# A change to a kernel

A Trainium2 kernel in raw Bass. Each change is traced through the code before it is run; then its result is given, and at the end why.

## The inputs

From the reference program:

~~~python
kernel_name = 'mk_prb_d1_jaxref_r4_2a484f'
_drawn_inputs = setup_inputs
def setup_inputs(seed: int=0):
    np.random.seed(seed)
    _w = jnp.asarray
    def _L0_attn_setup():
        import jax, jax.numpy as jnp
        import numpy as np
        N_HEADS = 16
        D_MODEL = 256
        SEQ_LEN = 512
        BATCH = 4
        key = jax.random.key(seed)
        k1, k2, k3 = jax.random.split(key, 3)
        std = 1.0 / np.sqrt(D_MODEL)
        x = jax.random.normal(k1, (BATCH, SEQ_LEN, D_MODEL), dtype=jnp.float32)
        w_qkv = std * jax.random.normal(k2, (D_MODEL, 3 * D_MODEL), dtype=jnp.float32)
        w_o = std * jax.random.normal(k3, (D_MODEL, D_MODEL), dtype=jnp.float32)
        return {'x': x, 'w_qkv': w_qkv, 'w_o': w_o}
    _L0_attn_in = _L0_attn_setup()
    def _L0_ffn_setup():
        import jax, jax.numpy as jnp
        import numpy as np
        B, T, C, E, K, CAP, H = (8, 512, 256, 8, 2, 1024, 1024)
        key = jax.random.key(seed)
        ks = jax.random.split(key, 6)
        s = 0.02
        return {'x': jax.random.normal(ks[0], (B, T, C), jnp.float32), 'rw1': s * jax.random.normal(ks[1], (C, H), jnp.float32), 'rb1': jnp.zeros((H,), jnp.float32), 'rw2': s * jax.random.normal(ks[2], (H, E), jnp.float32), 'rb2': jnp.zeros((E,), jnp.float32), 'ew1': s * jax.random.normal(ks[3], (E, C, H), jnp.float32), 'eb1': jnp.zeros((E, H), jnp.float32), 'ew2': s * jax.random.normal(ks[4], (E, H, C), jnp.float32), 'eb2': jnp.zeros((E, C), jnp.float32)}
    _L0_ffn_in = _L0_ffn_setup()
    _d = {'L0_attn_x': _L0_attn_in['x'], 'L0_attn_w_qkv': _L0_attn_in['w_qkv'], 'L0_attn_w_o': _L0_attn_in['w_o'], 'L0_ffn_rw1': _L0_ffn_in['rw1'], 'L0_ffn_rb1': _L0_ffn_in['rb1'], 'L0_ffn_rw2': _L0_ffn_in['rw2'], 'L0_ffn_rb2': _L0_ffn_in['rb2'], 'L0_ffn_ew1': _L0_ffn_in['ew1'], 'L0_ffn_eb1': _L0_ffn_in['eb1'], 'L0_ffn_ew2': _L0_ffn_in['ew2'], 'L0_ffn_eb2': _L0_ffn_in['eb2']}
    _x0 = _d['L0_attn_x']
    _d['L0_attn_x'] = jax.random.normal(jax.random.fold_in(jax.random.key(seed), 1), (8, 1024, 256), dtype=_x0.dtype)
    del _x0
    return _d
def setup_inputs(seed=0):
    import zlib
    import numpy as np
    out = dict(_drawn_inputs(seed))
    spreads = {'L0_ffn_rb1': (0.0, 0.1),
     'L0_ffn_rb2': (0.0, 0.1),
     'L0_ffn_eb1': (0.0, 0.423),
     'L0_ffn_eb2': (0.0, 0.1)}
    factors = {}
    for name, (base, spread) in spreads.items():
        noise = np.random.default_rng([zlib.crc32(name.encode()), seed]).standard_normal(out[name].shape)
        drawn = base * np.exp(spread * noise) if base else spread * noise
        out[name] = jnp.asarray(drawn.astype(out[name].dtype))
    for name, factor in factors.items():
        out[name] = (out[name] * factor).astype(out[name].dtype)
    return out
~~~

## The kernel

This version passes the check below. Parts that the changes do not touch are left out, as marked.

~~~python
from contextlib import ExitStack
import concourse.bass as bass
from concourse import mybir
F32 = mybir.dt.float32
F32R = mybir.dt.float32r
BF16 = mybir.dt.bfloat16
U32 = mybir.dt.uint32
I32 = mybir.dt.int32
ALU = mybir.AluOpType
ACT = mybir.ActivationFunctionType
AX = mybir.AxisListType.X
P = 128
BIG = 1.0e30
LOWEST = -3.4028234663852886e38
EPS = 1e-5
PARTS = 3
TERMS_Q = (0, 0, 0, 1, 1, 2)
TERMS_K = (0, 1, 2, 0, 1, 0)
def layer_kernel(nc, x, w_qkv, w_o, rw1, rb1, rw2, rb2, ew1, eb1, ew2, eb2, out):
    B, T, C = x.shape
    N = B * T
    H = rw1.shape[1]
    E = rw2.shape[1]
    CAP = 1024
    NH, DH = 16, 16
    KC = C // P
    MH = H // P
    BLK = 512
    TB = BLK // P
    HG = 4
    NG = NH // HG
    U = B * NG
    KT = T // P
    NT = len(TERMS_Q)
    KR = NT * DH
    ROW = 272
    TOKC, PVC = C, C + 4
    CH = 256
    assert (C, H, E, T, B) == (256, 1024, 8, 1024, 8) and N // BLK == 2 * B
    spare = nc.dram_tensor("spare", (P, C), F32).ap()
    disp = nc.dram_tensor("disp", (E * CAP, ROW), F32).ap()
    qkd = nc.dram_tensor("qk_parts", (B, 2, PARTS, 2, C, 512), BF16).ap()
    vhd = nc.dram_tensor("v_ones", (B, NG, P, KT, HG * 32), F32).ap()
    outf = out.rearrange("b t d -> (b t) d")
    ctx = ExitStack()
    with ctx:
        def sb(name, shape, dt=F32, stack=ctx):
            return stack.enter_context(nc.sbuf_tensor(name, shape, dt))
        def sem(name):
            return ctx.enter_context(nc.semaphore(name))
        ident = sb("ident", [P, P])
        causal = sb("causal", [P, 512], BF16)
        before = sb("before", [P, P], BF16)
        onesb = sb("onesb", [P, P], BF16)
        sum4 = sb("sum4", [P, E])
        woh = sb("woh", [P, KC, C], F32R)
        wol = sb("wol", [P, KC, C], F32R)
        biasT = sb("biasT", [P, 9 * MH])
        RB = 8 * MH
        phase = sem("phase")
        qs = [sb(f"qs{i}", [P, 2, HG, 512], BF16) for i in range(2)]
        ks = [sb(f"ks{i}", [P, 2, HG, 512], BF16) for i in range(4)]
# ... lines 63 to 69 left out
        banks = [ctx.enter_context(nc.psum_tensor(f"bank{i}", [P, 512], F32)) for i in range(8)]
        p1 = ExitStack()
        stage = sb("stage", [P, KC, H], stack=p1)
        wqs = sb("wqs", [P, KC, 3 * C], stack=p1)
        wos = sb("wos", [P, KC, C], stack=p1)
        brow = sb("brow", [9 * MH, P], stack=p1)
        rw1h = sb("rw1h", [P, KC, H], F32R, p1)
        rw1l = sb("rw1l", [P, KC, H], F32R, p1)
        wqh = sb("wqh", [P, KC, 3 * C], F32R, p1)
        wql = sb("wql", [P, KC, 3 * C], F32R, p1)
        rw2p = sb("rw2p", [P, MH, 32], F32, p1)
        rb2b = sb("rb2b", [P, E], F32, p1)
        fill = sb("fill", [P, 8, ROW], F32, p1)
        xb = [sb(f"xb{i}", [P, TB, C], F32, p1) for i in range(2)]
        xn = [sb(f"xn{i}", [P, TB, ROW], F32, p1) for i in range(2)]
# ... lines 85 to 90 left out
        vst = sb("vst", [P, TB, NH, 32], F32, p1)
# ... lines 92 to 98 left out
        one = {n: sb(n, [P, TB], F32, p1) for n in
               ("top0", "top1", "f0", "f1", "gap", "egap", "den2", "w0", "w1", "tokf")}
        m8 = sb("m8", [P, TB, E], BF16, p1)
        msum = sb("msum", [P, E], F32, p1)
        carry = sb("carry", [P, E], BF16, p1)
# ... lines 104 to 133 left out
        s_load = sem("small_loads")
        s_rw1 = sem("rw1_loaded")
        s_wq = sem("wqkv_loaded")
        s_outx = sem("out_holds_x")
        s_fill = sem("disp_filled")
        c_pool = sem("constants_by_pool")
        sum4_step = sem("sum4_step")
        k_ones = sem("ones_rows_of_k")
        c_dve = sem("constants_by_dve")
        c_bias = sem("bias_transposed")
        x_ready = [sem(f"x_ready{i}") for i in range(2)]
        var_ready = sem("variance_ready")
        rstd_ready = sem("rstd_ready")
        ln_done = sem("ln_done")
# ... lines 148 to 167 left out
        scat = [sem(f"scattered{i}") for i in range(2)]
# ... lines 169 to 209 left out
        bL, bR = banks[6], banks[7]
        GA, GD = 6, 8
        def g_end(g):
            if g < 8:
                return ("A", g // 2) if g % 2 == 0 else ("D", g // 2)
            return ("A", 4 + g - 8) if g < 10 else ("D", 4 + g - 10)
        def g_value(n, g):
            if g < 0:
                n, g = n - 1, g + 14
            who, k = g_end(g)
            return (g_act, (n + 2) * GA + k + 1) if who == "A" else (g_dve, (n + 2) * GD + k + 1)
        WO_AT = [["W0"], ["W1", "W2"], ["W3"], []]
        USES = []
# ... lines 223 to 226 left out
        FU = len(USES)
        FA = sum(e == "A" for _, _, e in USES)
        FD = FU - FA
        USE = {(g, k): n for n, (g, k, _) in enumerate(USES)}
        assert FU % 2 == 0
        def f_end(b, n):
            if n < 0:
                b, n = b - 1, n + FU
            who = USES[n][2]
            k = sum(USES[i][2] == who for i in range(n))
            return (f_act, (b + 1) * FA + k + 1) if who == "A" else (f_dve, (b + 1) * FD + k + 1)
        def f_full(b, g, k):
            return b * FU + USE[(g, k)] + 1
# ... lines 240 to 243 left out
        def f_bank(g, k):
            return ringF[USE[(g, k)] % 2]
        ADDS = [(g, k) for g, k, _ in USES if k[0] in "SW"]
        ADD = {gk: n for n, gk in enumerate(ADDS)}
        NA = len(ADDS)
        def add_done(b, n):
            return 16 + b * NA * 16 + 16 * (n + 1)
        STEP2 = [(0, k) for k in range(4)] + [(1, k) for k in range(8)]
        STEP1 = [(q, 0) for q in range(4)] + [(4, 0), (4, 1), (5, 0), (6, 0), (7, 1), (7, 0), (6, 1), (5, 1)]
        NS = 12
        DIAG = [s for s, (c, kt) in enumerate(STEP2) if P * kt >= 512 * c]
        APART = 1000
        WORK = {"T": 4, "M": 1, "H": 12, "S": 24, "W": 12}
        def widths(slot):
            s, j = slot // HG, slot % HG
            qt, kc = STEP1[s]
            n2 = [512 * (c_ + 1) - max(P * k_, 512 * c_) for c_, k_ in STEP2]
            return n2[s], 512 if kc < qt // 4 else P * (qt % 4 + 1), n2[s - 1] if s and j == HG - 1 else 0
        ATT0, ATT1 = 20, 4
        M_AT = {"M1": 1, "M0": 25}
# ... lines 264 to 300 left out
        SCHEDULE = [schedule(g) for g in range(NG)]
        def slices(g, slot):
            return SCHEDULE[g][0][slot]
        def after(g, slot, kinds, lag):
            return [k for k, z in SCHEDULE[g][1].items() if k[0] in kinds and slot == z + lag]
        def unended(g, kinds, lag):
            return [k for k, z in SCHEDULE[g][1].items() if k[0] in kinds and NS * HG <= z + lag]
        def att_value(b, gg, c):
            return 4 + 4 * b + {(0, 0): 2, (0, 1): 3, (1, 0): 4, (1, 1): 5}[gg, c]
        def next_blk(i, p):
            return (1, i) if p == 0 else (0, i + 1)
        block = ctx.enter_context(nc.Block())
        @block.sync
        def _(sp):
            for i in range(4):
                sp.sem_inc(q_stored[i], 16)
            sp.sem_inc(v_stored, 16)
            x_blk = x.rearrange("b (c t p) d -> (b c) p t d", t=TB, p=P)
            def load_x(blk, p):
                sp.dma_start(xb[p][:, :, :], x_blk[blk, :, :, :]).then_inc(x_ready[p], 16)
            load_x(0, 0)
            sp.dma_start(stage[:, :, :], rw1.rearrange("(k p) n -> p k n", p=P)).then_inc(s_rw1, 16)
            sp.dma_start(wqs[:, :, :], w_qkv.rearrange("(k p) n -> p k n", p=P)).then_inc(s_wq, 16)
            sp.dma_start(brow[0:8 * MH, :], eb1.rearrange("e (m p) -> (e m) p", p=P)).then_inc(s_load, 16)
            sp.dma_start(brow[8 * MH:9 * MH, :], rb1.rearrange("(m p) -> m p", p=P)).then_inc(s_load, 16)
            sp.dma_start(rb2b[:, :], rb2.rearrange("(a e) -> a e", a=1).to_broadcast([P, E])).then_inc(s_load, 16)
            sp.wait_ge(c_dve, 1)
            sp.dma_start(rw2p[:, :, 0:E], rw2.rearrange("(m p) e -> p m e", p=P)).then_inc(s_load, 16)
            sp.dma_start(wos[:, :, :], w_o.rearrange("(k p) n -> p k n", p=P)).then_inc(s_load, 16)
            for i in range(2):
                sp.wait_ge(scat[i], 16)
            sp.wait_ge(c_pool, 2)
            for a in range(E):
                sp.dma_start(disp[a * CAP:(a + 1) * CAP, :].rearrange("(n p) r -> p n r", p=P),
                             fill[:, :, :]).then_inc(s_fill, 16)
            def load_stack(dst, which, terms, b, g, ready):
                for t, part in enumerate(terms):
                    sp.dma_start(dst[DH * t:DH * (t + 1), :, :, :].rearrange("r c j t -> r c (j t)"),
                                 qkd[b, which, part, :, HG * DH * g:HG * DH * (g + 1), :]
                                 .rearrange("c (d j) t -> d c (j t)", d=DH)).then_inc(ready, 16)
            def load_v(b, g, buf):
                sp.dma_start(vh[buf][:, :, :, :], vhd[b, g, :, :, :]).then_inc(v_ready[buf], 16)
            def load_disp(c, buf):
                sp.dma_start(xd[buf][:, :, :], disp.rearrange("(c s p) r -> c p s r", s=2, p=P)[c, :, :, :]
                             ).then_inc(xd_ready[buf], 16)
            def load_w1(e):
                sp.dma_start(wstage[:, :].rearrange("p (k n) -> p k n", k=KC),
                             ew1.rearrange("e (k p) n -> e p k n", p=P)[e, :, :, :]).then_inc(w1_ld, 16)
            def load_w2(e):
                sp.dma_start(wstage[:, :].rearrange("p (m n) -> p m n", m=MH),
                             ew2.rearrange("e (m p) n -> e p m n", p=P)[e, :, :, :]).then_inc(w2_ld, 16)
            def loads(i, p):
                n = 2 * i + p
                q, iq = next_blk(i, p)
                sp.wait_ge(ln_done, n + 1)
                load_x((n + 1) % (2 * B), q)
                if p == 0:
                    sp.dma_start(out[i, :, :], x[i, :, :]).then_inc(s_outx, 16)
            def stores(i, p):
                n = 2 * i + p
                s, v = g_value(n, 9)
                sp.wait_ge(s, v)
                for g in range(NG):
                    sp.dma_start(vhd[i, g, :, TB * p:TB * (p + 1), :],
                                 vst[:, :, HG * g:HG * (g + 1), :].rearrange("p t j e -> p t (j e)")
                                 ).then_inc(v_stored, 16)
                for k in range(4):
                    sp.wait_ge(split_done, 4 + 4 * n + k + 1)
                    sp.dma_start(qkd[i, k // 2, :, p, P * (k % 2):P * (k % 2 + 1), :]
                                 .rearrange("a r t -> r a t"), qst[k][:, :, :]).then_inc(q_stored[k], 16)
# ... lines 371 to 386 left out
            for k in range(4):
                sp.wait_ge(q_stored[k], 16 + 16 * 2 * B)
            sp.wait_ge(v_stored, 16 + 16 * 4 * 2 * B)
            sp.wait_ge(x_ready[0], 16 * (B + 1))
            sp.wait_ge(s_outx, 16 * B)
            for i in range(2):
                sp.wait_ge(scat[i], 16 + 128 * B)
            sp.sem_inc(phase, 1)
            sp.wait_ge(phase, 5)
            def store_max(u, h, g):
                sp.wait_ge(mp_ready, 1 + 2 * u + h + 1)
                for r in range(PARTS):
                    sp.dma_start(qs[g][KR + r:KR + r + 1, h, :, :]
                                 .rearrange("a j (t q) -> a (j t) q", q=P),
                                 mparts[h][:, r, :]).then_inc(m_rows[h], 16)
            def pack(b, g, c):
                u = NG * b + g
                sp.wait_ge(att_done, 2 + 2 * u + c + 1)
                sp.sem_inc(sp_passed, 1)
                sp.wait_ge(att_split, att_value(b - 1, g // 2, c))
                for j in range(HG):
                    row = DH * (HG * (g % 2) + j)
                    sp.dma_start(attc[row:row + DH, g // 2, 512 * c:512 * (c + 1)], att[c][32 * j:32 * j + DH, :]
                                 ).then_inc(att_moved[c], 16)
# ... lines 411 to 445 left out
            for i in range(4):
                sp.wait_ge(qk_ready[i], 192 * (B + (1 if i < 2 else 0)))
            sp.wait_ge(v_ready[0], 16 * (2 * B + 1))
            sp.wait_ge(xd_ready[0], 16 * (2 * B + 1))
# ... lines 450 to 453 left out
        @block.gpsimd
        def _(pool):
            pool.sem_inc(split_done, 4)
            fi = fill[:, :, :].bitcast(I32)
            nc.gpsimd.memset(fill[:, :, :], 0.0).then_inc(c_pool, 1)
            pool.wait_ge(c_pool, 1)
            nc.gpsimd.iota(fi[:, :, TOKC:TOKC + 1], pattern=[[0, 8], [0, 1]], base=N, channel_multiplier=1
                           ).then_inc(c_pool, 1)
            nc.gpsimd.memset(ident[:, :], 0.0)
            nc.gpsimd.memset(causal[:, :], 0.0)
            nc.gpsimd.memset(before[:, :], 1.0)
# ... lines 465 to 470 left out
                           allow_small_or_imprecise_dtypes=True)
            nc.gpsimd.iota(one["tokf"][:, :], pattern=[[P, TB]], base=0, channel_multiplier=1,
                           allow_small_or_imprecise_dtypes=True).then_inc(c_pool, 1)
            pool.wait_ge(c_pool, 3)
            nc.gpsimd.affine_select(out=ident[:, :], in_=ident[:, :], compare_op=ALU.not_equal, fill=1.0, base=0,
                                    pattern=[[-1, P]], channel_multiplier=1)
            nc.gpsimd.affine_select(out=causal[:, 512 - P:512], in_=causal[:, 512 - P:512], compare_op=ALU.is_ge,
# ... lines 478 to 480 left out
            for j in range(4):
                nc.gpsimd.affine_select(out=sum4[:, :], in_=sum4[:, :], compare_op=ALU.not_equal, fill=1.0,
                                        base=-32 * j, pattern=[[-1, E]], channel_multiplier=1).then_inc(sum4_step, 1)
                pool.wait_ge(sum4_step, j + 1)
            pool.sem_inc(c_pool, 1)
            pool.wait_ge(c_pool, 4)
            def inverse_deviation(n):
                pool.wait_ge(var_ready, n + 1)
                nc.gpsimd.tensor_tensor(rstd[:, :], veps[:, :], minus_half[:, :], ALU.pow).then_inc(rstd_ready, 1)
            for a, (lo, hi) in zip((scat[0], scat[1], added), ((0, 32), (32, 64), (64, 128))):
                pool.dma_start(spare[lo:hi, :], fill[lo:hi, 0, 0:C]).then_inc(a, 16)
            inverse_deviation(0)
            for i in range(4):
                o = nc.gpsimd.memset(ks[i][:, :, :, :], 1.0)
            o.then_inc(k_ones, 1)
            pool.wait_ge(s_fill, 16 * E)
            def settled():
                pool.sem_inc(pool_passed, 1)
            with pool.Fori(0, B) as i:
                for p in range(2):
                    n = 2 * i + p
                    inverse_deviation(n + 1)
                    for k in range(4):
                        pool.wait_ge(b2_done, 4 * n + k + 1)
                        nc.gpsimd.tensor_tensor(qst[k][:, 2, :], res[k][:, :], qst[k][:, 1, :],
                                                ALU.subtract).then_inc(split_done, 1)
                    pool.wait_ge(slot_ready, n + 1)
                    settled()
                    for k in range(2):
                        for t in range(TB):
                            nc.gpsimd.indirect_dma_start(
                                out=disp, out_offset=bass.IndirectOffsetOnAxis(
                                    ap=slots[p][:, TB * k + t:TB * k + t + 1], axis=0),
                                in_=xn[p][:, t, :], in_offset=None,
                                bounds_check=E * CAP - 1, oob_is_err=False).then_inc(scat[p], 16)
            for i in range(2):
                pool.wait_ge(scat[i], 16 + 128 * B)
            pool.wait_ge(added, 16)
            pool.drain().then_inc(phase, 1)
            pool.wait_ge(phase, 5)
            pool.sem_inc(h_split, 2)
            def low_w(e, i, hi_sem, done, wh, wl):
                pool.wait_ge(hi_sem, 4 * e + i + 1)
                q = slice(512 * i, 512 * (i + 1))
                nc.gpsimd.tensor_tensor(wl[:, q], wstage[:, q], wh[:, q].bitcast(F32), ALU.subtract).then_inc(done, 1)
            def mask(u, s):
                pool.wait_ge(exp_done, 2 + 48 * u + 4 * s + 4)
                settled()
                nc.gpsimd.affine_select(out=pt[s % 2][:, :, 0:P], in_=pt[s % 2][:, :, 0:P], compare_op=ALU.is_ge,
                                        fill=0.0, base=0, pattern=[[0, HG], [1, P]], channel_multiplier=-1
                                        ).then_inc(masked, 1)
            def low_att(b, gg, c):
                pool.wait_ge(att_hi, att_value(b, gg, c) - 4)
                q = slice(512 * c, 512 * (c + 1))
                nc.gpsimd.tensor_tensor(attl[:, gg, q], attc[:, gg, q], atth[:, gg, q].bitcast(F32), ALU.subtract
                                        ).then_inc(att_split, 1)
            def add_wo(b, r, prev):
                pool.wait_ge(added, prev)
                settled()
                pool.dma_start(outf.rearrange("(b k t p) c -> b k p t c", k=4, t=2, p=P)[b, r, :, :, :],
                               wob[r % 2][:, :, :], accum_op=ALU.add).then_inc(added, 16)
            def part(b, g, k):
                u = NG * b + g
                if k[0] == "H":
                    r = int(k[1])
                    pool.wait_ge(h_hi, 4 * u + r + 1)
                    nc.gpsimd.tensor_tensor(hl[:, 2 * r:2 * r + 2, :], hf[r % 2][:, :, :],
                                            hh[:, 2 * r:2 * r + 2, :].bitcast(F32), ALU.subtract).then_inc(h_split, 1)
                if k[0] == "S":
                    pool.wait_ge(added, add_done(b, ADD[(g, k)] - 1))
# ... lines 551 to 617 left out
        def _(act):
            act.sem_inc(g_act, 2 * GA)
            def high(k, n, q):
                act.wait_ge(xT_ready, n + 1)
                nc.scalar.activation(xTh[q][:, k, :], bT[k][:, :], ACT.Copy).then_inc(hi_done, 1)
            act.wait_ge(c_bias, 2)
            act.wait_ge(c_dve, 2)
            for k in range(KC):
                high(k, 0, 0)
            with act.Fori(0, B) as i:
                for p in range(2):
                    n = 2 * i + p
                    q, iq = next_blk(i, p)
# ... lines 631 to 635 left out
                    for k in range(2):
                        act.wait_ge(g_ready, 14 * n + 8 + k + 1)
                        nc.scalar.activation(vst[:, 2 * k:2 * k + 2, :, 0:DH],
                                             ringG[(14 * p + 8 + k) % 4][:, :].rearrange("p (t h d) -> p t h d", t=2, d=DH),
                                             ACT.Copy).then_inc(g_act, 1)
                    def second(k):
                        s, v = g_value(n, 10 + k)
                        act.wait_ge(s, v)
                        nc.scalar.activation(qst[k][:, 1, :], res[k][:, :], ACT.Copy).then_inc(b2_done, 1)
                    for k in range(4):
                        if k == 2:
# ... lines 647 to 662 left out
            RS = 1.0 / float(C) ** 0.5
            def exps(u, s, j):
                c, kt = STEP2[s]
                nq = 512 * (c + 1) - max(P * kt, 512 * c)
                if j == 0:
                    act.wait_ge(av_done, NS * u + s + 1)
                act.wait_ge(s2_ready, 48 * u + 4 * s + j + 1)
                nc.scalar.activation(pt[s % 2][:, j, 0:nq], bS2[j % 2][:, 0:nq], ACT.Exp, scale=RS
                                     ).then_inc(exp_done, 1)
            def high_chunk(bank):
                nc.scalar.activation(dTh[:, :, :], bank[:, :].rearrange("p (k n) -> p k n", k=KC), ACT.Copy
                                     ).then_inc(dhi_done, 1)
            def part(b, g, k):
# ... lines 676 to 688 left out
                if k[0] == "W":
# ... lines 690 to 692 left out
                    nc.scalar.activation(wob[r % 2][:, :, :], f_bank(g, k)[:, :].rearrange("p (t c) -> p t c", t=2),
                                         ACT.Copy).then_inc(f_act, 1)
            def high_att(b, gg, c, moved):
                act.wait_ge(att_moved[c], moved)
                q = slice(512 * c, 512 * (c + 1))
                nc.scalar.activation(atth[:, gg, q], attc[:, gg, q], ACT.Copy).then_inc(att_hi, 1)
            def high_h(b, g, k):
                r = int(k[1])
                s, v = f_end(b, USE[(g, k)])
                act.wait_ge(s, v)
                nc.scalar.activation(hh[:, 2 * r:2 * r + 2, :], hf[r % 2][:, :, :], ACT.Copy).then_inc(h_hi, 1)
            def high_w(e, i, ld, hi_sem, wh):
                act.wait_ge(ld, 16 * (e + 1))
                nc.scalar.activation(wh[:, 512 * i:512 * (i + 1)], wstage[:, 512 * i:512 * (i + 1)], ACT.Copy
                                     ).then_inc(hi_sem, 1)
# ... lines 708 to 733 left out
            for r in range(4):
                if r == 2:
                    high_att(B - 1, 1, 1, 64 + 64 * U)
                act.wait_ge(added, add_done(B, r - 2) if r >= 2 else add_done(B, -1))
                act.wait_ge(f_ready, B * FU + r + 1)
                nc.scalar.activation(wob[r % 2][:, :, :], ringF[r % 2][:, :].rearrange("p (t c) -> p t c", t=2),
                                     ACT.Copy).then_inc(f_act, 1)
        @block.vector
        def _(dve):
            chain = {"base": 0, "n": 0}
            def link(ins):
                chain["n"] += 1
                ins.then_inc(dstep, 1)
                dve.wait_ge(dstep, chain["base"] + chain["n"])
            dve.sem_inc(g_dve, 2 * GD)
            dve.sem_inc(ln_done, 1)
            dve.sem_inc(lt_done, 1)
            dve.sem_inc(p_read, 1)
            nc.vector.memset(rw2p[:, :, :], 0.0).then_inc(c_dve, 1)
            nc.vector.memset(vst[:, :, :, :], 1.0)
            nc.vector.memset(carry[:, :], 0.0)
            for i in range(2):
                nc.vector.memset(xn[i][:, :, C:ROW], 0.0)
            dve.wait_ge(s_rw1, 16)
            link(nc.vector.tensor_copy(rw1h[:, :, :], stage[:, :, :]))
            nc.vector.tensor_tensor(rw1l[:, :, :], stage[:, :, :], rw1h[:, :, :].bitcast(F32), ALU.subtract
                                    ).then_inc(c_dve, 2)
            def layer_norm(n, q, iq):
                dve.wait_ge(x_ready[q], 16 * (iq + 1))
                for t in range(TB):
                    o = nc.vector.bn_stats(stats[:, t, :], xb[q][:, t, :])
                link(o)
                dve.sem_inc(dve_passed, 1)
                for t in range(TB):
                    o = nc.vector.bn_aggr(mv[:, t, :], stats[:, t, :])
                link(o)
                nc.vector.tensor_scalar(veps[:, :], mv[:, :, 1], EPS, None, ALU.add).then_inc(var_ready, 1)
                dve.wait_ge(rstd_ready, n + 1)
                dve.wait_ge(scat[q], 16 + 128 * iq)
                for t in range(TB):
                    o = nc.vector.tensor_scalar(xn[q][:, t, 0:C], xb[q][:, t, :], mv[:, t, 0:1], rstd[:, t:t + 1],
                                                ALU.subtract, ALU.mult)
                o.then_inc(ln_done, 1)
            def low(k, n, q):
                dve.wait_ge(hi_done, 2 * n + k + 1)
                nc.vector.tensor_tensor(xTl[q][:, k, :], bT[k][:, :], xTh[q][:, k, :].bitcast(F32), ALU.subtract
                                        ).then_inc(lo_done, 1)
            layer_norm(0, 0, 0)
            dve.wait_ge(c_bias, 1)
            nc.vector.tensor_copy(biasT[:, :], bL[:, 0:9 * MH]).then_inc(c_bias, 1)
            dve.wait_ge(s_wq, 16)
            dve.wait_ge(c_pool, 4)
            for k in range(KC):
                src = wqs[:, k, :].rearrange("p (g j s d) -> p s g d j", s=3, d=DH, j=HG)
                dh = wqh[:, k, 0:2 * C].rearrange("p (s g d j) -> p s g d j", s=2, d=DH, j=HG)
                dl = wql[:, k, 0:2 * C].rearrange("p (s g d j) -> p s g d j", s=2, d=DH, j=HG)
                vsrc = wqs[:, k, :].rearrange("p (h s d) -> p h s d", s=3, d=DH)[:, :, 2, :]
                vdh = wqh[:, k, 2 * C:3 * C].rearrange("p (h d) -> p h d", d=DH)
                vdl = wql[:, k, 2 * C:3 * C].rearrange("p (h d) -> p h d", d=DH)
                for s in range(2):
                    for g in range(NG):
                        nc.vector.tensor_copy(dh[:, s, g, :, :], src[:, s, g, :, :])
                link(nc.vector.tensor_copy(vdh, vsrc))
                for s in range(2):
                    for g in range(NG):
                        nc.vector.tensor_tensor(dl[:, s, g, :, :], src[:, s, g, :, :],
                                                dh[:, s, g, :, :].bitcast(F32), ALU.subtract)
                o = nc.vector.tensor_tensor(vdl, vsrc, vdh.bitcast(F32), ALU.subtract)
            o.then_inc(c_dve, 1)
            for k in range(KC):
                low(k, 0, 0)
            dve.wait_ge(s_load, 16 * 5)
            link(nc.vector.tensor_copy(woh[:, :, :], wos[:, :, :]))
            nc.vector.tensor_tensor(wol[:, :, :], wos[:, :, :], woh[:, :, :].bitcast(F32), ALU.subtract
                                    ).then_inc(c_dve, 1)
            start = chain["n"]
            def bc(ap):
                return ap.rearrange("p (t a) -> p t a", a=1).to_broadcast([P, TB, E])
            with dve.Fori(0, B) as i:
                S_ = small
                chain["base"] = start + i * CHAIN1
                chain["n"] = 0
                for p in range(2):
# ... lines 817 to 823 left out
                    dve.wait_ge(l_ready, n + 1)
                    nc.vector.tensor_copy(ltp[:, :], bL[:, :]).then_inc(lt_done, 1)
                    def rest(k):
                        dve.wait_ge(b1_done, 4 * n + k + 1)
                        dve.wait_ge(split_done, 4 * n + k + 1)
                        nc.vector.tensor_tensor(res[k][:, :], ringG[(14 * p + 10 + k) % 4][:, :],
                                                qst[k][:, 0, :], ALU.subtract).then_inc(g_dve, 1)
                    rest(0)
                    dve.wait_ge(s_ready, n + 1)
# ... lines 833 to 891 left out
            def reduce(u, s, j, par):
                qt, kc = STEP1[s]
                nk = 512 if kc < qt // 4 else P * (qt % 4 + 1)
                dve.wait_ge(s1_ready, 48 * u + 4 * s + j + 1)
                dst = mxA[par][:, j, qt:qt + 1] if qt < 4 else mxB[par][:, j, qt - 4, kc:kc + 1]
                bank = bS1[j % 2][:, 0:nk]
                if kc == qt // 4:
                    dve.sem_inc(dve_passed, 1)
                    nc.vector.tensor_tensor_reduce(bank, bank, causal[:, 512 - nk:512], 1.0, LOWEST, ALU.add, ALU.max,
                                                   accum_out=dst).then_inc(s1_max, 1)
                else:
                    nc.vector.tensor_reduce(dst, bank, AX, ALU.max).then_inc(s1_max, 1)
            def max_parts(u, h):
                M = 2 * u + h
# ... lines 906 to 916 left out
            def late_max(u, par):
                dve.wait_ge(s1_max, APART + 2 + 48 * (u + 1))
                nc.vector.tensor_reduce(mxBr[:, :], mxB[par][:, :, :, :].rearrange("p j t k -> p (j t) k"), AX, ALU.max
                                        ).then_inc(mb_ready, 1)
            def attend(u, g, c, stage):
                D = 3 * (2 * u + c)
# ... lines 923 to 940 left out
            def chunk_rows(i, e):
                nc.vector.tensor_copy(tok[i][:, :], xd[i][:, :, TOKC].bitcast(U32))
                nc.vector.tensor_copy(wgt[i][:, :].rearrange("p (s a) -> p s a", a=1), xd[i][:, :, bass.ds(e + PVC, 1)]
                                      ).then_inc(tok_done, 1)
            def low_chunk(bank):
                return nc.vector.tensor_tensor(dTl[:, :, :], bank[:, :].rearrange("p (k n) -> p k n", k=KC),
                                               dTh[:, :, :].bitcast(F32), ALU.subtract)
            def part(b, g, k):
# ... lines 949 to 957 left out
                if k[0] == "S":
                    r = int(k[1])
                    n = ADD[(g, k)]
                    dve.wait_ge(added, add_done(b, ADD[(g - 1, k)]) if g else add_done(b, -1))
                    dve.wait_ge(eb2_ld, 16 * (b + 1))
                    dve.wait_ge(f_ready, f_full(b, g, k))
# ... lines 964 to 979 left out
            with dve.Fori(0, B) as b:
                for g in range(NG):
                    u = NG * b + g
                    if g == 0:
                        nc.vector.tensor_copy(ebias[:, :], biasT[:, bass.ds(b * MH, MH)]).then_inc(eb_ready, 1)
                        dve.wait_ge(eb_ready, b + 1)
                    for slot in range(NS * HG):
# ... lines 987 to 1002 left out
        def _(pe):
            mm = nc.tensor.matmul
            def pass3(dst, ah, al, bh, bl, t, first, last):
                a, b = ((ah, bh), (ah, bl), (al, bh))[t]
                return mm(dst, a, b, start=(first and t == 0), stop=(last and t == 2))
            def mm3(dst, ah, al, bh, bl, first, last):
                mm(dst, ah, bh, start=first, stop=False)
                mm(dst, ah, bl, start=False, stop=False)
                return mm(dst, al, bh, start=False, stop=last)
            pe.wait_ge(c_pool, 4)
            pe.wait_ge(s_load, 16 * 5)
            pe.wait_ge(c_dve, 1)
            nc.tensor.transpose(bL[:, 0:9 * MH], brow[:, :], ident[0:9 * MH, 0:9 * MH]).then_inc(c_bias, 1)
            pe.wait_ge(c_bias, 2)
            def transposes(n, q):
                pe.wait_ge(ln_done, n + 2)
                for k in range(KC):
                    for t in range(TB):
                        o = nc.tensor.transpose(bT[k][:, P * t:P * (t + 1)], xn[q][:, t, P * k:P * (k + 1)], ident[:, :])
                o.then_inc(xT_ready, 1)
            transposes(0, 0)
            pe.wait_ge(c_dve, 4)
            with pe.Fori(0, B) as i:
                for p in range(2):
                    n = 2 * i + p
                    q, iq = next_blk(i, p)
                    xh, xl = xTh[p], xTl[p]
                    def free(g):
                        s, v = g_value(n, g - 4)
                        pe.wait_ge(s, v)
                        return ringG[(14 * p + g) % 4]
# ... lines 1034 to 1037 left out
                            o = mm3(dst[:, :], rw1h[:, k, P * m:P * (m + 1)], rw1l[:, k, P * m:P * (m + 1)],
                                    xh[:, k, :], xl[:, k, :], k == 0, k == KC - 1)
                        o.then_inc(g_ready, 1)
                    for h in range(2):
                        dst = free(8 + h)
                        for t in range(2):
                            ts = slice(P * (2 * h + t), P * (2 * h + t + 1))
# ... lines 1045 to 1057 left out
                    def qk_tile(k):
                        dst = free(10 + k)
                        for c in range(KC):
                            o = mm3(dst[:, :], wqh[:, c, P * k:P * (k + 1)], wql[:, c, P * k:P * (k + 1)],
                                    xh[:, c, :], xl[:, c, :], c == 0, c == KC - 1)
                        o.then_inc(g_ready, 1)
# ... lines 1064 to 1084 left out
            def s1_chunk(u, s, j, g):
                qt, kc = STEP1[s]
                nk = P * (qt % 4 + 1) if kc == qt // 4 else 512
                pe.wait_ge(s1_max, APART + 48 * u + 4 * s + j + 1)
                bank = bS1[j % 2]
                o = mm(bank[:, 0:nk], qs[g][0:KR, qt // 4, j, P * (qt % 4):P * (qt % 4 + 1)], ks[g][0:KR, kc, j, 0:nk],
                       start=True, stop=True)
                o.then_inc(s1_ready, 1)
            def s2_chunk(u, s, j, g):
                c, kt = STEP2[s]
                q0 = max(P * kt, 512 * c)
                nq = 512 * (c + 1) - q0
                pe.wait_ge(exp_done, 48 * u + 4 * s + j + 1)
                bank = bS2[j % 2]
                o = mm(bank[:, 0:nq], ks[g][0:KR + PARTS, kt // 4, j, P * (kt % 4):P * (kt % 4 + 1)],
                       qs[g][0:KR + PARTS, c, j, q0 - 512 * c:512],
                       start=True, stop=True)
                o.then_inc(s2_ready, 1)
# ... lines 1103 to 1119 left out
            def chunk_transpose(dst, buf, i):
                c, st = i // 2, i % 2
                return nc.tensor.transpose(dst[:, CH * c + P * st:CH * c + P * (st + 1)],
                                           xd[buf][:, st, P * c:P * (c + 1)], ident[:, :])
            def wo_pass(dst, r, i):
                t, gg, n = i // 6, i // 3 % 2, i % 3
                ts = slice(P * (2 * r + t), P * (2 * r + t + 1))
                return pass3(dst[:, C * t:C * (t + 1)], atth[:, gg, ts], attl[:, gg, ts], woh[:, gg, :], wol[:, gg, :],
                             n, gg == 0, gg == KC - 1)
# ... lines 1129 to 1228 left out
_INS = ['L0_attn_x', 'L0_attn_w_qkv', 'L0_attn_w_o', 'L0_ffn_rw1', 'L0_ffn_rb1', 'L0_ffn_rw2', 'L0_ffn_rb2',
        'L0_ffn_ew1', 'L0_ffn_eb1', 'L0_ffn_ew2', 'L0_ffn_eb2']
_OUTS = [((8, 1024, 256), 'float32')]
def kernel(**inputs):
# ... lines 1233 to 1238 left out
    for name in _INS:
        a = _np.ascontiguousarray(inputs[name])
        arrays[f"in_{name}_dram"] = a
        args.append(nc.dram_tensor(f"in_{name}_dram", a.shape, _mybir.dt.from_np(a.dtype), kind="ExternalInput").ap())
    for i, (shape, dtype) in enumerate(_OUTS):
        dt = _mybir.dt.from_np(_np.dtype(dtype))
        args.append(nc.dram_tensor(f"out_{i}_dram", shape, dt, kind="ExternalOutput").ap())
# ... lines 1246 to 1250 left out
~~~

## The check

Each version is built for the chip and then run in the instruction-level simulator with its race detector on. The run must end, and the outputs must be finite and agree with the reference within bounds. A version can fail by a data race, a semaphore race, a deadlock, NaN or inf, wrong values, a read of memory that it has not written, or a refusal by the build. The simulator fills memory that was never written with NaN and refuses most reads of bytes that still belong to an earlier tile.

## Change 1, to the kernel above

~~~diff
--- before.py
+++ after.py
@@ -1,3 +1,4 @@
+import struct
 from contextlib import ExitStack
 import concourse.bass as bass
 from concourse import mybir
@@ -13,6 +14,7 @@
 BIG = 1.0e30
 LOWEST = -3.4028234663852886e38
 EPS = 1e-5
+ONES2 = struct.unpack("<f", struct.pack("<I", 0x3F803F80))[0]
 PARTS = 3
 TERMS_Q = (0, 0, 0, 1, 1, 2)
 TERMS_K = (0, 1, 2, 0, 1, 0)
@@ -134,12 +136,18 @@
         s_load = sem("small_loads")
         s_rw1 = sem("rw1_loaded")
         s_wq = sem("wqkv_loaded")
+        s_wo = sem("wo_loaded")
         s_outx = sem("out_holds_x")
         s_fill = sem("disp_filled")
         c_pool = sem("constants_by_pool")
+        c_fill = sem("fill_tile_ready")
+        c_rw2 = sem("rw2_zeroed")
+        c_rest = sem("tiles_with_pads_set")
+        rw1_hi, rw1_lo = sem("rw1_hi"), sem("rw1_lo")
+        wq_hi, wq_lo = sem("wqkv_hi"), sem("wqkv_lo")
+        wo_hi = sem("wo_hi")
         sum4_step = sem("sum4_step")
         k_ones = sem("ones_rows_of_k")
-        c_dve = sem("constants_by_dve")
         c_bias = sem("bias_transposed")
         x_ready = [sem(f"x_ready{i}") for i in range(2)]
         var_ready = sem("variance_ready")
@@ -309,6 +317,14 @@
             return 4 + 4 * b + {(0, 0): 2, (0, 1): 3, (1, 0): 4, (1, 1): 5}[gg, c]
         def next_blk(i, p):
             return (1, i) if p == 0 else (0, i + 1)
+        def wq_given(k, s):
+            w = wqs[:, k, :]
+            if s < 2:
+                return w.rearrange("p (g j s d) -> p s g d j", s=3, d=DH, j=HG)[:, s, :, :, :]
+            return w.rearrange("p (h s d) -> p h s d", s=3, d=DH)[:, :, 2, :]
+        def wq_part(w, k, s):
+            w = w[:, k, C * s:C * (s + 1)]
+            return w.rearrange("p (g d j) -> p g d j", d=DH, j=HG) if s < 2 else w.rearrange("p (h d) -> p h d", d=DH)
         block = ctx.enter_context(nc.Block())
         @block.sync
         def _(sp):
@@ -320,16 +336,17 @@
                 sp.dma_start(xb[p][:, :, :], x_blk[blk, :, :, :]).then_inc(x_ready[p], 16)
             load_x(0, 0)
             sp.dma_start(stage[:, :, :], rw1.rearrange("(k p) n -> p k n", p=P)).then_inc(s_rw1, 16)
-            sp.dma_start(wqs[:, :, :], w_qkv.rearrange("(k p) n -> p k n", p=P)).then_inc(s_wq, 16)
             sp.dma_start(brow[0:8 * MH, :], eb1.rearrange("e (m p) -> (e m) p", p=P)).then_inc(s_load, 16)
             sp.dma_start(brow[8 * MH:9 * MH, :], rb1.rearrange("(m p) -> m p", p=P)).then_inc(s_load, 16)
             sp.dma_start(rb2b[:, :], rb2.rearrange("(a e) -> a e", a=1).to_broadcast([P, E])).then_inc(s_load, 16)
-            sp.wait_ge(c_dve, 1)
+            sp.dma_start(wqs[:, :, :], w_qkv.rearrange("(k p) n -> p k n", p=P)).then_inc(s_wq, 16)
+            load_x(1, 1)
+            sp.wait_ge(c_rw2, 1)
             sp.dma_start(rw2p[:, :, 0:E], rw2.rearrange("(m p) e -> p m e", p=P)).then_inc(s_load, 16)
-            sp.dma_start(wos[:, :, :], w_o.rearrange("(k p) n -> p k n", p=P)).then_inc(s_load, 16)
+            sp.dma_start(wos[:, :, :], w_o.rearrange("(k p) n -> p k n", p=P)).then_inc(s_wo, 16)
             for i in range(2):
                 sp.wait_ge(scat[i], 16)
-            sp.wait_ge(c_pool, 2)
+            sp.wait_ge(c_fill, 2)
             for a in range(E):
                 sp.dma_start(disp[a * CAP:(a + 1) * CAP, :].rearrange("(n p) r -> p n r", p=P),
                              fill[:, :, :]).then_inc(s_fill, 16)
@@ -351,9 +368,8 @@
                              ew2.rearrange("e (m p) n -> e p m n", p=P)[e, :, :, :]).then_inc(w2_ld, 16)
             def loads(i, p):
                 n = 2 * i + p
-                q, iq = next_blk(i, p)
-                sp.wait_ge(ln_done, n + 1)
-                load_x((n + 1) % (2 * B), q)
+                sp.wait_ge(ln_done, n + 2)
+                load_x((n + 2) % (2 * B), p)
                 if p == 0:
                     sp.dma_start(out[i, :, :], x[i, :, :]).then_inc(s_outx, 16)
             def stores(i, p):
@@ -387,7 +403,8 @@
             for k in range(4):
                 sp.wait_ge(q_stored[k], 16 + 16 * 2 * B)
             sp.wait_ge(v_stored, 16 + 16 * 4 * 2 * B)
-            sp.wait_ge(x_ready[0], 16 * (B + 1))
+            for i in range(2):
+                sp.wait_ge(x_ready[i], 16 * (B + 1))
             sp.wait_ge(s_outx, 16 * B)
             for i in range(2):
                 sp.wait_ge(scat[i], 16 + 128 * B)
@@ -454,11 +471,6 @@
         @block.gpsimd
         def _(pool):
             pool.sem_inc(split_done, 4)
-            fi = fill[:, :, :].bitcast(I32)
-            nc.gpsimd.memset(fill[:, :, :], 0.0).then_inc(c_pool, 1)
-            pool.wait_ge(c_pool, 1)
-            nc.gpsimd.iota(fi[:, :, TOKC:TOKC + 1], pattern=[[0, 8], [0, 1]], base=N, channel_multiplier=1
-                           ).then_inc(c_pool, 1)
             nc.gpsimd.memset(ident[:, :], 0.0)
             nc.gpsimd.memset(causal[:, :], 0.0)
             nc.gpsimd.memset(before[:, :], 1.0)
@@ -471,7 +483,7 @@
                            allow_small_or_imprecise_dtypes=True)
             nc.gpsimd.iota(one["tokf"][:, :], pattern=[[P, TB]], base=0, channel_multiplier=1,
                            allow_small_or_imprecise_dtypes=True).then_inc(c_pool, 1)
-            pool.wait_ge(c_pool, 3)
+            pool.wait_ge(c_pool, 1)
             nc.gpsimd.affine_select(out=ident[:, :], in_=ident[:, :], compare_op=ALU.not_equal, fill=1.0, base=0,
                                     pattern=[[-1, P]], channel_multiplier=1)
             nc.gpsimd.affine_select(out=causal[:, 512 - P:512], in_=causal[:, 512 - P:512], compare_op=ALU.is_ge,
@@ -483,15 +495,29 @@
                                         base=-32 * j, pattern=[[-1, E]], channel_multiplier=1).then_inc(sum4_step, 1)
                 pool.wait_ge(sum4_step, j + 1)
             pool.sem_inc(c_pool, 1)
-            pool.wait_ge(c_pool, 4)
+            pool.wait_ge(c_pool, 2)
             def inverse_deviation(n):
                 pool.wait_ge(var_ready, n + 1)
                 nc.gpsimd.tensor_tensor(rstd[:, :], veps[:, :], minus_half[:, :], ALU.pow).then_inc(rstd_ready, 1)
+            inverse_deviation(0)
+            fi = fill[:, :, :].bitcast(I32)
+            nc.gpsimd.memset(fill[:, :, :], 0.0).then_inc(c_fill, 1)
+            pool.wait_ge(c_fill, 1)
+            nc.gpsimd.iota(fi[:, :, TOKC:TOKC + 1], pattern=[[0, 8], [0, 1]], base=N, channel_multiplier=1
+                           ).then_inc(c_fill, 1)
+            pool.wait_ge(c_fill, 2)
             for a, (lo, hi) in zip((scat[0], scat[1], added), ((0, 32), (32, 64), (64, 128))):
                 pool.dma_start(spare[lo:hi, :], fill[lo:hi, 0, 0:C]).then_inc(a, 16)
-            inverse_deviation(0)
+            for k in range(KC):
+                pool.wait_ge(wq_hi, k + 1)
+                for s in range(3):
+                    o = nc.gpsimd.tensor_tensor(wq_part(wql, k, s), wq_given(k, s), wq_part(wqh, k, s).bitcast(F32),
+                                                ALU.subtract)
+                o.then_inc(wq_lo, 1)
+            pool.wait_ge(wo_hi, 1)
+            nc.gpsimd.tensor_tensor(wol[:, :, :], wos[:, :, :], woh[:, :, :].bitcast(F32), ALU.subtract)
             for i in range(4):
-                o = nc.gpsimd.memset(ks[i][:, :, :, :], 1.0)
+                o = nc.gpsimd.memset(ks[i][:, :, :, :].bitcast(F32), ONES2)
             o.then_inc(k_ones, 1)
             pool.wait_ge(s_fill, 16 * E)
             def settled():
@@ -620,10 +646,19 @@
             def high(k, n, q):
                 act.wait_ge(xT_ready, n + 1)
                 nc.scalar.activation(xTh[q][:, k, :], bT[k][:, :], ACT.Copy).then_inc(hi_done, 1)
-            act.wait_ge(c_bias, 2)
-            act.wait_ge(c_dve, 2)
+            act.wait_ge(s_rw1, 16)
+            nc.scalar.activation(rw1h[:, :, :], stage[:, :, :], ACT.Copy).then_inc(rw1_hi, 1)
             for k in range(KC):
                 high(k, 0, 0)
+            act.wait_ge(s_wq, 16)
+            for k in range(KC):
+                for s in range(3):
+                    o = nc.scalar.activation(wq_part(wqh, k, s), wq_given(k, s), ACT.Copy)
+                o.then_inc(wq_hi, 1)
+            act.wait_ge(s_wo, 16)
+            nc.scalar.activation(woh[:, :, :], wos[:, :, :], ACT.Copy).then_inc(wo_hi, 1)
+            act.wait_ge(c_bias, 2)
+            act.wait_ge(c_rest, 1)
             with act.Fori(0, B) as i:
                 for p in range(2):
                     n = 2 * i + p
@@ -749,16 +784,8 @@
             dve.sem_inc(ln_done, 1)
             dve.sem_inc(lt_done, 1)
             dve.sem_inc(p_read, 1)
-            nc.vector.memset(rw2p[:, :, :], 0.0).then_inc(c_dve, 1)
-            nc.vector.memset(vst[:, :, :, :], 1.0)
-            nc.vector.memset(carry[:, :], 0.0)
-            for i in range(2):
-                nc.vector.memset(xn[i][:, :, C:ROW], 0.0)
-            dve.wait_ge(s_rw1, 16)
-            link(nc.vector.tensor_copy(rw1h[:, :, :], stage[:, :, :]))
-            nc.vector.tensor_tensor(rw1l[:, :, :], stage[:, :, :], rw1h[:, :, :].bitcast(F32), ALU.subtract
-                                    ).then_inc(c_dve, 2)
-            def layer_norm(n, q, iq):
+            nc.vector.memset(rw2p[:, :, :], 0.0).then_inc(c_rw2, 1)
+            def layer_norm(n, q, iq, first=False):
                 dve.wait_ge(x_ready[q], 16 * (iq + 1))
                 for t in range(TB):
                     o = nc.vector.bn_stats(stats[:, t, :], xb[q][:, t, :])
@@ -769,7 +796,8 @@
                 link(o)
                 nc.vector.tensor_scalar(veps[:, :], mv[:, :, 1], EPS, None, ALU.add).then_inc(var_ready, 1)
                 dve.wait_ge(rstd_ready, n + 1)
-                dve.wait_ge(scat[q], 16 + 128 * iq)
+                if not first:
+                    dve.wait_ge(scat[q], 16 + 128 * iq)
                 for t in range(TB):
                     o = nc.vector.tensor_scalar(xn[q][:, t, 0:C], xb[q][:, t, :], mv[:, t, 0:1], rstd[:, t:t + 1],
                                                 ALU.subtract, ALU.mult)
@@ -778,34 +806,20 @@
                 dve.wait_ge(hi_done, 2 * n + k + 1)
                 nc.vector.tensor_tensor(xTl[q][:, k, :], bT[k][:, :], xTh[q][:, k, :].bitcast(F32), ALU.subtract
                                         ).then_inc(lo_done, 1)
-            layer_norm(0, 0, 0)
+            layer_norm(0, 0, 0, first=True)
+            dve.wait_ge(rw1_hi, 1)
+            nc.vector.tensor_tensor(rw1l[:, :, :], stage[:, :, :], rw1h[:, :, :].bitcast(F32), ALU.subtract
+                                    ).then_inc(rw1_lo, 1)
+            for k in range(KC):
+                low(k, 0, 0)
+            dve.wait_ge(s_load, 16 * 4)
             dve.wait_ge(c_bias, 1)
             nc.vector.tensor_copy(biasT[:, :], bL[:, 0:9 * MH]).then_inc(c_bias, 1)
-            dve.wait_ge(s_wq, 16)
-            dve.wait_ge(c_pool, 4)
-            for k in range(KC):
-                src = wqs[:, k, :].rearrange("p (g j s d) -> p s g d j", s=3, d=DH, j=HG)
-                dh = wqh[:, k, 0:2 * C].rearrange("p (s g d j) -> p s g d j", s=2, d=DH, j=HG)
-                dl = wql[:, k, 0:2 * C].rearrange("p (s g d j) -> p s g d j", s=2, d=DH, j=HG)
-                vsrc = wqs[:, k, :].rearrange("p (h s d) -> p h s d", s=3, d=DH)[:, :, 2, :]
-                vdh = wqh[:, k, 2 * C:3 * C].rearrange("p (h d) -> p h d", d=DH)
-                vdl = wql[:, k, 2 * C:3 * C].rearrange("p (h d) -> p h d", d=DH)
-                for s in range(2):
-                    for g in range(NG):
-                        nc.vector.tensor_copy(dh[:, s, g, :, :], src[:, s, g, :, :])
-                link(nc.vector.tensor_copy(vdh, vsrc))
-                for s in range(2):
-                    for g in range(NG):
-                        nc.vector.tensor_tensor(dl[:, s, g, :, :], src[:, s, g, :, :],
-                                                dh[:, s, g, :, :].bitcast(F32), ALU.subtract)
-                o = nc.vector.tensor_tensor(vdl, vsrc, vdh.bitcast(F32), ALU.subtract)
-            o.then_inc(c_dve, 1)
-            for k in range(KC):
-                low(k, 0, 0)
-            dve.wait_ge(s_load, 16 * 5)
-            link(nc.vector.tensor_copy(woh[:, :, :], wos[:, :, :]))
-            nc.vector.tensor_tensor(wol[:, :, :], wos[:, :, :], woh[:, :, :].bitcast(F32), ALU.subtract
-                                    ).then_inc(c_dve, 1)
+            nc.vector.memset(vst[:, :, :, :], 1.0)
+            nc.vector.memset(carry[:, :], 0.0)
+            for i in range(2):
+                o = nc.vector.memset(xn[i][:, :, C:ROW], 0.0)
+            o.then_inc(c_rest, 1)
             start = chain["n"]
             def bc(ap):
                 return ap.rearrange("p (t a) -> p t a", a=1).to_broadcast([P, TB, E])
@@ -1009,19 +1023,18 @@
                 mm(dst, ah, bh, start=first, stop=False)
                 mm(dst, ah, bl, start=False, stop=False)
                 return mm(dst, al, bh, start=False, stop=last)
-            pe.wait_ge(c_pool, 4)
-            pe.wait_ge(s_load, 16 * 5)
-            pe.wait_ge(c_dve, 1)
-            nc.tensor.transpose(bL[:, 0:9 * MH], brow[:, :], ident[0:9 * MH, 0:9 * MH]).then_inc(c_bias, 1)
-            pe.wait_ge(c_bias, 2)
             def transposes(n, q):
                 pe.wait_ge(ln_done, n + 2)
                 for k in range(KC):
                     for t in range(TB):
                         o = nc.tensor.transpose(bT[k][:, P * t:P * (t + 1)], xn[q][:, t, P * k:P * (k + 1)], ident[:, :])
                 o.then_inc(xT_ready, 1)
+            pe.wait_ge(c_pool, 2)
             transposes(0, 0)
-            pe.wait_ge(c_dve, 4)
+            pe.wait_ge(s_load, 16 * 4)
+            nc.tensor.transpose(bL[:, 0:9 * MH], brow[:, :], ident[0:9 * MH, 0:9 * MH]).then_inc(c_bias, 1)
+            pe.wait_ge(rw1_lo, 1)
+            pe.wait_ge(c_bias, 2)
             with pe.Fori(0, B) as i:
                 for p in range(2):
                     n = 2 * i + p
@@ -1038,6 +1051,7 @@
                             o = mm3(dst[:, :], rw1h[:, k, P * m:P * (m + 1)], rw1l[:, k, P * m:P * (m + 1)],
                                     xh[:, k, :], xl[:, k, :], k == 0, k == KC - 1)
                         o.then_inc(g_ready, 1)
+                    pe.wait_ge(wq_lo, KC)
                     for h in range(2):
                         dst = free(8 + h)
                         for t in range(2):
~~~

### Trace

**Step 1. The hunks in order.**
- Constant `ONES2`, the fp32 whose bits are 0x3F803F80.
- Semaphores: `c_dve` goes; `s_wo`, `c_fill`, `c_rw2`, `c_rest`, `rw1_hi`, `rw1_lo`, `wq_hi`, `wq_lo`, `wo_hi` arrive.
- Views `wq_given` and `wq_part` over `wqs`, `wqh`, `wql`.
- SP: `wqs` loads later, `load_x(1, 1)` is added, `wos` moves from `s_load` to `s_wo`, the `disp` fill waits on `c_fill`.
- SP `loads`: waits `ln_done` at n+2, loads block n+2 into `xb[p]`; the tail waits both `x_ready`.
- Pool: `fill` is built after `inverse_deviation(0)`; `wql`, `wol` move here; the `ks` memset is fp32.
- ACT: produces `rw1h`, `wqh`, `woh`; waits `c_bias` and `c_rest` before the loop.
- DVE: memsets move later, the first `scat` wait goes, weight splits go except `rw1l`.
- PE: `transposes(0, 0)` precedes the bias transpose; new waits on `rw1_lo` and `wq_lo`.

**Step 2. `xb` prefetch.** Does a load overwrite a block still being read? `ln_done` starts at 1 by `sem_inc`, and `layer_norm(m)` raises it to m+2. For n=0, `wait_ge(ln_done, 2)` means norm 0 has read `xb[0]`; block 2 then goes there. At n=7 (p=1), a value of 9 means norm 7 is done and block 9 enters `xb[1]`. At n=15, 17 means norm 15 is done and block 17%16=1 enters `xb[1]`, unread.

Reader counts: in trip i, p=0, `layer_norm(n+1, 1, i)` wants `x_ready[1]` at 16(i+1): the preload plus i calls of `loads(., 1)`. For p=1 it wants `x_ready[0]` at 16(i+2): the preload plus i+1 calls of `loads(., 0)`. The last is 16*9=144, supplied at n=14. Each semaphore has one load in flight, since the next is issued after the norm that waited for the previous. The tail waits both at 16(B+1), so no load is running when p1 memory changes owner.

**Step 3. Does the stronger wait in `loads` close a cycle?** Norm n needs block n, issued at trip n-2 (or before the loop), so it never needs the load that waits on it. The placement of `loads` against `stores` in SP's loop is left out. The old form put norm n+1 behind `loads(n)`, a tighter dependency; nothing printed makes a ring.

**Step 4. `s_load` count.** Increments: two for `brow`, one for `rb2b`, one for `rw2p`, making 64. DVE and PE wait for `16 * 4`. `rw2p` waits for `c_rw2`, DVE's first memset, so zeroing precedes the load. `wos` now counts alone in `s_wo`, which ACT awaits at 16.

**Step 5. Startup cycle check.** Pool reaches `inverse_deviation(0)` after its constants and needs `var_ready` 1. DVE gives it after `x_ready[0]`, which SP issued first. DVE then gets `rstd_ready` 1 and raises `ln_done` to 2. PE has `c_pool` 2 and transposes. ACT waits `s_rw1`, writes `rw1h`, then serves `high`. DVE's `rw1_hi` wait is met before ACT needs anything further from DVE. SP stands at `scat[i]` 16 until Pool's spare DMAs, which follow `fill`; Pool then waits for `wq_hi`, whose only demands are `s_wq` and ACT's earlier work. `s_fill` comes from SP after `c_fill` 2. Every wait has a producer ahead of it.

**Step 6. Pool constants.** Old values 1 and 2 of `c_pool` belonged to `fill`. Now the `tokf` iota gives 1 and the `sem_inc` after the `sum4_step` waits gives 2. PE waits for 2 before `ident`. DVE lost `dve.wait_ge(c_pool, 4)`: does it still follow `causal` and `tokf`? It waits for `rstd_ready` 1, whose instruction sits after `pool.wait_ge(c_pool, 2)`. That closes it.

The GPSIMD page of the Trainium skill warns that consecutive Pool instructions do not synchronise its cores. The `fill` memset and iota are separated by `c_fill` 1, and the spare DMAs wait for 2. Each `wql` subtraction reads ACT's output and DMA data, not a preceding Pool result.

**Step 7. Removed first `scat` wait.** `layer_norm(0)` writes `xn[0]`, which no scatter has read; the spare DMAs read `fill`. Norm 1 still waits for `scat[1]` at 16, norm 2 for `scat[0]` at 144. SP's wait at 16 cannot be met by scatters, which wait for SP's `s_fill`.

**Step 8. Weight splits.** `wq_given(k, 0)` has strides g 192, d 1, j 48 with counts 4, 16, 4; `wq_part` has 64, 4, 1. They pair elementwise, matching the old `p s g d j` mapping. Three free dimensions: the DVE operands page of the Trainium skill gives the tensor-tensor layout three 3-D patterns, and the SBUF page counts partitions apart, so they fit. For s=2, h and d are 16 by 16. All operands are SBUF, legal for ACT and Pool.

Who orders them? `wq_hi` rises once per k on the last of three in-order activations; Pool waits k+1; `wq_lo` reaches 2=KC. PE waits KC before the first V product, and the `qk_tile` order follows the same wait. `rw1h` reaches PE through `rw1_hi` then `rw1_lo`. `wol` has no increment: its reader `wo_pass` is a phase 2 helper, and Pool's `drain().then_inc(phase, 1)` covers it. `woh` is before `wo_hi`, and Pool waited for that, so the same drain carries it.

**Step 9. Moved memsets.** `vst` ones: ACT waits for `c_rest` before its loop, and SP stores after `g_act`. `xn` pads: `transposes(0, 0)` reads only columns below C, and DVE has passed `hi_done` 2 anyway. The scatter waits for DVE's `slot_ready`. Is `carry` covered for PE? PE's `c_bias` 2 precedes that memset. The PE lines reading it are left out; rank work needs `m8`, produced by DVE later in the same FIFO, so a DVE semaphore there covers it. This is the softest point.

**Step 10. PSUM.** `bL` receives the bias transpose, DVE copies it after `c_bias` 1, and PE passes `c_bias` 2 before the loop rewrites `bL`. Moving `transposes(0, 0)` ahead touches `bT` only; ACT reads first, then DVE by `hi_done`.

**Step 11. `ks` memset.** The last dimension of 512 bf16 becomes 256 fp32, covering every byte. 0x3F803F80 is an exact double and fp32, and each half is bf16 1.0. `k_ones` is still on the last memset.

**Step 12. DVE chain.** Two links remain before `start = chain["n"]`, so `start` follows automatically, and every `link` wait matches its count.

**Step 13. Weighing.** No fault is established. The riskiest new access is PE's read of `wqh`/`wql`, closed by `pe.wait_ge(wq_lo, KC)`; the prefetch into `xb` is closed by `sp.wait_ge(ln_done, n + 2)`. Residual doubt lies with the unprinted `carry` reader. The forecast is a pass.

Verdict before the run: it passes the check (chance of passing: 87 in 100).

### Result

The version passed the check. It also gave the right result on a Trainium2 chip.

## Why change 1 passed

A near version failed with a data race:

~~~text
RaceCondition: Serialization hazard (Pool instruction with Q7 core 6 writing SBUF partitions 96-111 then Pool instruction with Q7 core 0 writing SBUF partitions 96-111): the earlier instruction is Pool instruction #34 and engine Pool is only synchronized with Pool instructions through #24 when the current instruction issues; two Q7 cores both reading, or both writing, the same 16 SBUF partitions at the same time can corrupt data and hang the Pool engine (seen on trn2 hardware). Make the Pool engine wait for the earlier instruction's completion before it issues the current one.
Earlier instruction:
[cut]
~~~

From that version to this one:

~~~diff
--- before.py
+++ after.py
@@ -518,5 +518,5 @@
             nc.gpsimd.tensor_tensor(wol[:, :, :], wos[:, :, :], woh[:, :, :].bitcast(F32), ALU.subtract)
             for i in range(4):
-                o = nc.gpsimd.memset(ks[i][KR:P, :, :, :].bitcast(F32), ONES2)
+                o = nc.gpsimd.memset(ks[i][:, :, :, :].bitcast(F32), ONES2)
             o.then_inc(k_ones, 1)
             pool.wait_ge(s_fill, 16 * E)
~~~

The easiest place to break was Pool's write of the ones rows of `ks`, now straight after the weight subtractions. `KR = NT * DH` is 6 × 16 = 96. The near version wrote `ks[i][KR:P, :, :, :]`, so its operand starts at partition 96. Q7 cores are counted from the start partition, so core 0 takes 96-111. A full-height Pool instruction gives those partitions to core 6. The message names exactly that pair: core 6 of #34 writing 96-111, then core 0. Pool was synchronised with itself only through #24.

Instruction #34 is likely the `wol` subtraction directly ahead: it covers all 128 partitions, carries no increment, and no wait stands between it and the first memset.

The passing line, `nc.gpsimd.memset(ks[i][:, :, :, :].bitcast(F32), ONES2)`, starts at 0. Core 6 then serves 96-111 in both instructions, and each core handles its own share in order. The rule is the message's: two Q7 cores must not both write, or both read, the same 16 partitions without a completion wait. The GPSIMD page supports it in part: consecutive Pool instructions are no barrier between cores. The bytes are right as well, since 0x3F803F80 is two bf16 ones.

The trace in hindsight. Steps 2, 5 and 8 carry the pass: the `ln_done` counts, the startup order and the `wq_lo` handover recount correctly. Step 11 checked only the bytes, bit pattern and `k_ones` increment of the `ks` memset. Step 6 cited the warning about Pool cores but applied it to reads of earlier Pool results, never to which core serves a partition when the start changes, which is where the near version broke. Step 9's `carry` reader and step 10's `bT` banks rest on lines left out, and step 3's placement of `loads` likewise; the simulator pass reports no race or deadlock there, and the chip run gave the right result.

To carry over. When work is moved onto Pool, or a Pool operand's start partition changes, compare the start partitions of neighbouring Pool instructions and map cores from each start; if two different cores get the same 16 partitions, look for a wait on the earlier one's completion.
